# A change to a kernel

A Trainium2 kernel in raw Bass. Each change is traced through the code before it is run; then its result is given, and at the end why.

## The inputs

From the reference program:

~~~python
kernel_name = 'mk_adj_resnorm_d2_adj_128_08a8eb'
_drawn_inputs = setup_inputs
def setup_inputs(seed: int = 0):
    np.random.seed(seed)
    _w = jnp.asarray
    def _rec_inputs():
        import jax
        import jax.numpy as jnp
        _gk = jax.random.key(seed)
        x = -0.000929 + 1 * jax.random.normal(jax.random.fold_in(_gk, 1), (2708, 128), jnp.float32)
        _w = (1.0 + jnp.arange(2708, dtype=jnp.float32)) ** -0.5
        _w = _w / _w.mean()
        _pij = jnp.clip(0.00590842 * _w[:, None] * _w[None, :], 0.0, 1.0)
        _a = jax.random.uniform(jax.random.fold_in(_gk, 2), (2708, 2708)) < _pij
        _af = _a.astype(jnp.float32)
        adj = _af
        return x, adj
    x, adj = _rec_inputs()
    def _L0_gnn_setup():
        import jax, jax.numpy as jnp
        import numpy as np
        N, D = (8192, 128)
        EDGE_PROB = 0.005
        COS_EPS = 1e-08
        key = jax.random.key(seed)
        kx, ka = jax.random.split(key)
        x = jax.random.normal(kx, (N, D), dtype=jnp.float32)
        adj = (jax.random.uniform(ka, (N, N)) < EDGE_PROB).astype(jnp.float32)
        return {'t': jnp.float32(0.0), 'x': x, 'adj': adj, 'alpha': jnp.float32(0.5), 'beta': jnp.float32(1.0)}
    _L0_gnn_all = _L0_gnn_setup()
    _L0_gnn_in = {k: v for k, v in _L0_gnn_all.items() if k in ('t', 'alpha', 'beta', )}
    del _L0_gnn_all
    def _L1_gnn_setup():
        import jax, jax.numpy as jnp
        import numpy as np
        N_NODE = 4096
        N_FEA_IN = 128
        N_FEA_OUT = 128
        key = jax.random.key(seed)
        k_x, k_a, k_w, k_att = jax.random.split(key, 4)
        stdv_w = 1.0 / np.sqrt(N_FEA_OUT)
        stdv_a = 1.0 / np.sqrt(2 * N_FEA_OUT)
        X = jax.random.normal(k_x, (N_NODE, N_FEA_IN), dtype=jnp.float32)
        A = jax.random.uniform(k_a, (N_NODE, N_NODE), dtype=jnp.float32)
        W = jax.random.uniform(k_w, (N_FEA_IN, N_FEA_OUT), minval=-stdv_w, maxval=stdv_w, dtype=jnp.float32)
        a = jax.random.uniform(k_att, (1, 2 * N_FEA_OUT), minval=-stdv_a, maxval=stdv_a, dtype=jnp.float32)
        return {'X': X, 'A': A, 'W': W, 'a': a}
    _L1_gnn_all = _L1_gnn_setup()
    _L1_gnn_in = {k: v for k, v in _L1_gnn_all.items() if k in ('W', 'a', )}
    del _L1_gnn_all
    return {
        "x": x,
        "adj": adj,
        "L0_gnn_t": _L0_gnn_in["t"],
        "L0_gnn_alpha": _L0_gnn_in["alpha"],
        "L0_gnn_beta": _L0_gnn_in["beta"],
        "L1_gnn_W": _L1_gnn_in["W"],
        "L1_gnn_a": _L1_gnn_in["a"],
    }
def setup_inputs(seed=0):
    import zlib
    import numpy as np
    out = dict(_drawn_inputs(seed))
    spreads = {}
    factors = {}
    for name, (base, spread) in spreads.items():
        noise = np.random.default_rng([zlib.crc32(name.encode()), seed]).standard_normal(out[name].shape)
        drawn = base * np.exp(spread * noise) if base else spread * noise
        out[name] = jnp.asarray(drawn.astype(out[name].dtype))
    for name, factor in factors.items():
        out[name] = (out[name] * factor).astype(out[name].dtype)
    return out
~~~

## The kernel

This version passes the check below. Parts that the changes do not touch are left out, as marked.

~~~python
from contextlib import ExitStack
import concourse.bass as bass
from concourse import mybir
P = 128
N = 2708
T = 22
NP = T * P
D = 128
LAST = N - (T - 1) * P
CH = [(c * 452, min(452, N - c * 452)) for c in range(6)]
NC = len(CH)
GRP = [(g * 4, min(4, T - g * 4)) for g in range(6)]
# ... lines 13 to 15 left out
NU = len(UNITS)
XS = 1024.0
SLOPE = 0.01
# ... lines 19 to 22 left out
RW = 452
LN_EXP_SET = 6
WN = 2
DS = WN + 1
# ... lines 27 to 32 left out
LOROWS = 96
# ... lines 34 to 38 left out
AX = mybir.AxisListType
# ... lines 40 to 44 left out
I32 = mybir.dt.int32
class Waiting:
    def __init__(self, eng):
        self.eng = eng
        self.met = {}
    def wait_ge(self, sem, value):
        if value > self.met.get(id(sem), 0):
            self.met[id(sem)] = value
            self.eng.wait_ge(sem, value)
    def covered(self):
        return dict(self.met)
    def only(self, met):
        self.met = dict(met)
# ... lines 58 to 61 left out
    def step(self, ins):
        self.n += 1
        ins.then_inc(self.sem, 1)
        return self.n
def rows_of(t):
    return P if t < T - 1 else LAST
def adj_resnorm2_kernel(nc, x, adjT, alpha, beta, W, a, rowk, out):
    with ExitStack() as ctx:
        def sb(name, shape, dt=F32):
            return ctx.enter_context(nc.sbuf_tensor(name, shape, dt))
        def sem(name):
            return ctx.enter_context(nc.semaphore(name))
        AT = sb("AT", [P, T, NP], FP8)
        AW = sb("AW", [P, 3, WN, N], FP8)
        FR = sb("FR", [P, 4256])
        EM = sb("EM", [P, T * D // 2])
        R1 = sb("R1", [P, R1N])
        X = sb("X", [P, NP])
        AO = sb("AO", [P, NP])
        XN = sb("XN", [P, NP])
        Wt = sb("Wt", [P, D])
        ident = sb("ident", [P, P])
        ac = sb("ac", [P, 2])[:, :]
        sm = sb("sm", [P, 22])
        st = sb("st", [P, 13, T])
        flag = sb("flag", [1, 1], I32)
        ln = sb("ln", [P, 24])
        ring = sb("ring", [P, 6, RW])
        TL = sb("TL", [P, 2 * RW])
# ... lines 91 to 102 stand in the diff
        XWb = [RF[:, 768 + q * 256:1024 + q * 256] for q in range(2)]
        Wrep, WTs = RF[:, 1280:1536], RF[:, 1536:1664]
        racc = [RF[:, 1920 + T * q:1920 + T * (q + 1)] for q in range(2)]
        wk = RF[:, 2008:2008 + 6 * T].rearrange("p (q t) -> p q t", q=6)
        parts = RF[:, 2140:2140 + 3 * T // 2].bitcast(BF16).rearrange("p (q t) -> p q t", q=3)
        PSALL = ctx.enter_context(nc.psum_tensor("PSALL", [P, 8, 512], F32))
        X3 = X[:, :].rearrange("p (t d) -> p t d", t=T)
        AO3 = AO[:, :].rearrange("p (t d) -> p t d", t=T)
        xh = AO[:, 0:NP // 2].bitcast(BF16).rearrange("p (t d) -> p t d", t=T)
        xl = AO[:, NP // 2:NP].bitcast(BF16).rearrange("p (t d) -> p t d", t=T)
        Mb = R1[:, 0:NP]
        AOT = R1[:, NP:2 * NP]
        ES = R1[:, 2 * NP:3 * NP]
        Fp = [R1[:, 3 * NP + q * RW:3 * NP + (q + 1) * RW].bitcast(BF16) for q in range(6)]
# ... lines 117 to 121 left out
        AWflat = AW[:, :, :, :].rearrange("p s q n -> p (s q n)").bitcast(BF16)
        rcb = R1[:, 0:2 * NP].rearrange("p (q n) -> p q n", q=2)
        rb = R1[:, 0:NP]
        cb = XN[:, :]
        Cb = [R1[:, 5632:7040].bitcast(BF16), R1[:, 7040:8448].bitcast(BF16),
              AWflat[:, 0:2816], AWflat[:, 2816:5632]]
        w88 = FR[:, 2312:2312 + T * NB // 2].bitcast(BF16).rearrange("p (t k) -> p t k", t=T)
        thr = FR[:, 3312:3312 + 2 * T].rearrange("p (q t) -> p q t", q=2)
        above_all, below_all = thr[:, 1, :], thr[:, 0, :]
        e_bias = FR[:, 3356:3356 + T]
        Rw = FR[:, 3378:3378 + WN * T].rearrange("p (q t) -> p q t", q=WN)
        r01w = FR[:, 3422:3422 + WN * T].rearrange("p (q t) -> p q t", q=WN)
# ... lines 134 to 139 stand in the diff
        r01n = FR[:, 4120:4120 + T]
        lhl = FR[:, 4144:4144 + T].bitcast(BF16).rearrange("p (q t) -> p q t", q=2)
        ncs, first_col = FR[:, 4170:4170 + T], FR[:, 4192:4192 + T]
        sU = R1[:, 8448:8448 + T * T].rearrange("p (t b) -> p t b", t=T)
        mLU = R1[:, 8932:8932 + T * T].bitcast(BF16).rearrange("p (t k) -> p t k", t=T)
# ... lines 145 to 151 stand in the diff
        DEN0 = N
        NDEN = T + 2 * DS
        den_f = R1[:, DEN0:DEN0 + T * P]
        den_f3 = den_f.rearrange("p (t j) -> p t j", t=T)
        den_w = R1[:, DEN0:DEN0 + NDEN * P].rearrange("p (t j) -> p t j", t=NDEN)
        den_h = R1[:, DEN0:DEN0 + NDEN * P].bitcast(BF16).rearrange("p (t j c) -> p t j c", t=NDEN, c=2)
        RB1 = DEN0 + NDEN * P
        erb = R1[:, RB1:RB1 + N]
        emptied = EM[:, :].bitcast(BF16)
        sums = [FR[0:NB, q * RW:(q + 1) * RW] for q in range(3)]
        tab = R1[:, RB1 + N:RB1 + N + N // 2].bitcast(BF16)
        rest = RB1 + N + N // 2
        cb3 = cb.rearrange("p (t j) -> p t j", t=T)
        pairs = [RF[:, 0:2 * RW], RF[:, 2 * RW:4 * RW], FR[:, 1408:1408 + 2 * RW], RF[:, 4 * RW:6 * RW]]
        NZ = 4
        tL = [R1[:, rest:rest + 2 * RW], TL[:, :]]
        XWh = X[:, :].bitcast(BF16).rearrange("p (t d c) -> p t d c", t=T, c=2)
# ... lines 169 to 173 left out
        tiny = sm[:, 9:10]
# ... lines 175 to 181 left out
        c99, isempty = rs, FR[:, 4216:4216 + T]
# ... lines 183 to 192 left out
        s_const, s_norm, s_xlrest = sem("s_const"), sem("s_norm"), sem("s_xlrest")
# ... lines 194 to 198 left out
        s_dve, s_dve2, s_top, s_up, s_bcol = (sem(n) for n in ("s_dve", "s_dve2", "s_top", "s_up", "s_bcol"))
# ... lines 200 to 213 left out
        s_cball, s_cbc, s_mask, s_count, s_win, s_tabs, s_pick, s_ebias, s_tabh, s_tab = (
            sem(n) for n in ("s_cball", "s_cbc", "s_mask", "s_count", "s_win", "s_tabs", "s_pick", "s_ebias",
                             "s_tabh", "s_tab"))
        s_denz, s_dene, s_denb = sem("s_denz"), sem("s_dene"), sem("s_denb")
        s_num, s_ln, s_sub, s_att1, s_alo, s_y, s_xws = (
            sem(n) for n in ("s_num", "s_ln", "s_sub", "s_att1", "s_alo", "s_y", "s_xws"))
        s_empty, s_emptymm, s_rbm, s_erb, s_c99, s_ends, s_negc, s_ncs = (
            sem(n) for n in ("s_empty", "s_emptymm", "s_rbm", "s_erb", "s_c99", "s_ends", "s_negc", "s_ncs"))
# ... lines 222 to 229 left out
        V, S, G, TE = nc.vector, nc.scalar, nc.gpsimd, nc.tensor
        CONST, ID_OK, PC_OK = 14, 2, 4
# ... lines 232 to 250 left out
        def halves_of(v):
            both = z_of(v).bitcast(BF16).rearrange("p (n c) -> p n c", c=2)
            return both[:, :, 1], both[:, :, 0]
        NV = NU // 2
        LAG = 3
        WIN = 5
        FIRST = 4
# ... lines 258 to 287 left out
        def _(eng):
# ... lines 289 to 343 left out
            met = gp.covered()
# ... lines 345 to 431 left out
        def _(eng):
# ... lines 433 to 446 left out
            def attention(shifted):
# ... lines 448 to 466 left out
                for c in range(0, NC, 2):
                    c0, w = CH[c]
# ... lines 469 to 475 left out
            met = av.covered()
# ... lines 477 to 484 left out
            for k, (t0, nt) in enumerate(SL):
                av.wait_ge(s_xp, 3 * k + 1)
                av.wait_ge(s_bcol, 1)
                S.activation(X3[:, t0:t0 + nt, :], X3[:, t0:t0 + nt, :], ACT.Identity, scale=sig).then_inc(s_xs, 1)
# ... lines 489 to 493 left out
            for t in range(T):
                S.activation(emptied[:, t * P:(t + 1) * P], ident[:, :], ACT.Copy, scale=isempty[:, t:t + 1]).then_inc(s_wE, 1)
            def xw_part(part, g):
                t0, nb = PAIR[g]
                w, h = nb * P, g % 2
                if part == "rows":
# ... lines 500 to 502 left out
                    S.activation(x1T[h][:, 0:w], PSALL[:, 4, 0:w], ACT.Copy).then_inc(s_x1Tc, 1)
                else:
# ... lines 505 to 512 left out
                    S.activation(XWb[h], PSALL[:, 4, 256:256 + w], ACT.Copy).then_inc(s_xwc, 1)
# ... lines 514 to 539 left out
            S.activation(l_w, srow, ACT.Exp, scale=SLOPE).then_inc(s_lexp, 1)
            av.wait_ge(s_lexp, 1)
            S.activation(lhl[:, 0, :], l_w, ACT.Copy).then_inc(s_lexp, 1)
            row_sum(0, T - 3)
            def spread_out(n):
                t0, nb = GRP[CORDER[n]]
                av.wait_ge(s_cball, n + 1)
                S.activation(cb[:, t0 * P:(t0 + nb) * P], PSALL[:, CBANK[CORDER[n]], 0:nb * P], ACT.Copy).then_inc(s_cbc, 1)
            av.wait_ge(s_sU, 1)
            S.activation(sU, sU, ACT.Exp).then_inc(s_eU, 1)
# ... lines 550 to 552 left out
            S.activation(w88[:, :, 0:T], wU, ACT.Copy).then_inc(s_whi, 1)
# ... lines 554 to 557 left out
            reg = {}
            def den_exp(jt, wide):
                if not wide:
                    av.wait_ge(s_win, WIN)
                    reg["wide"] = eng.value_load(win[0:1, T + jt:T + jt + 1], min_val=0, max_val=1)
                met = av.covered()
                with eng.If(reg["wide"] == wide):
                    av.wait_ge(s_denz, 3 * (jt + 1))
                    s = T + jt % 2 * DS
                    part = den_w[:, 0:T, :] if wide else den_w[:, s:s + DS, :]
                    S.activation(part, part, ACT.Exp).then_inc(s_dene, 1)
                av.only(met)
            def sums_out(c):
                c0, w = CH[c]
                av.wait_ge(s_blocks, c + 1)
                if c >= 3:
                    av.wait_ge(s_sel, c - 2)
                S.activation(sums[c % 3][:, 0:w], PSALL[0:NB, c, 0:w], ACT.Copy).then_inc(s_sums, 1)
            def table_high(c):
                c0, w = CH[c]
                av.wait_ge(s_sel, c + 1)
                S.activation(tab[:, c0:c0 + w], PSALL[:, c, 0:w], ACT.Copy).then_inc(s_tabh, 1)
            sums_out(0)
            sums_out(1)
            table_high(0)
            sums_out(2)
            table_high(1)
            sums_out(3)
# ... lines 586 to 617 stand in the diff
                S.activation(xpY[:, t0:t0 + nb, 0, :], PSALL[:, g, 0:nb * P].rearrange("p (b d) -> p b d", b=nb),
                             ACT.Identity, scale=up_y).then_inc(s_yhi, 1)
        @block.vector
        def _(eng):
            dv = Waiting(eng)
            own = Chain(s_dve)
            def scale_of(n, source, factor, up, down):
                dv.wait_ge(s_scale, 2 * n + 1)
                k = own.step(V.tensor_reduce(top, source[0], AX.X, ALU.max))
                dv.wait_ge(own.sem, k)
                V.tensor_scalar(top, top, 1e-30, None, ALU.max).then_inc(s_top, 1)
# ... lines 629 to 632 left out
            for h, (t0, nt) in enumerate(((0, 11), (11, 11))):
                dv.wait_ge(s_square, h + 1)
                V.tensor_reduce(sq[:, t0:t0 + nt], xx[:, t0:t0 + nt, :], AX.X, ALU.add).then_inc(s_sq, 1)
# ... lines 636 to 640 left out
            def split_low(g):
# ... lines 642 to 644 left out
                V.tensor_tensor(xnl[:, sl], PSALL[:, g % 2, 0:nb * P], xnh[:, sl], ALU.subtract).then_inc(s_xnl, 1)
# ... lines 646 to 652 left out
            V.tensor_tensor(xl[:, 0:4, :], X3[:, 0:4, :], xh[:, 0:4, :], ALU.subtract).then_inc(s_xlfirst, 1)
            V.tensor_reduce(pm, nrm, AX.X, ALU.max).then_inc(s_pm, 1)
# ... lines 655 to 667 left out
            def maxima():
                for u, (jt, c) in enumerate(UNITS):
# ... lines 670 to 676 left out
                    V.scalar_tensor_tensor(z, PSALL[0:rows, 6 + u % 2, 0:w], bcol[0:rows, :],
                                           AT[0:rows, jt, c0:c0 + w], ALU.mult, ALU.mult).then_inc(s_maxz, 1)
# ... lines 679 to 684 left out
                for t in range(T):
# ... lines 686 to 688 left out
                    V.tensor_reduce(eal[0:cols, :], PSALL[0:cols, 6, 0:P], AX.X, ALU.max).then_inc(s_maxz, 1)
# ... lines 690 to 694 left out
            def attention(shifted):
# ... lines 696 to 698 left out
                for u in range(NU + 4):
                    if u < NU:
# ... lines 701 to 709 left out
                        if c == 0:
                            dv.wait_ge(s_deg, 2 * jt + 1)
                            for e1, t0, t1 in ((P, 0, T - 1), (LAST, T - 1, T)):
                                V.tensor_tensor(deg[0:e1, t0:t1], deg[0:e1, t0:t1], PSALL[0:e1, b, DEG + t0:DEG + t1],
                                                ALU.add).then_inc(s_deg, 1)
# ... lines 715 to 736 left out
                for c in range(1, NC, 2):
                    c0, w = CH[c]
# ... lines 739 to 745 left out
            met = dv.covered()
# ... lines 747 to 859 left out
            def valued(kind, k):
                dv.wait_ge(s_dve2, k)
# ... lines 862 to 864 left out
            def in_order(kind, dst):
# ... lines 866 to 868 left out
                dv.wait_ge(s_dve2, k)
                k = own.step(V.tensor_tensor(wk[:, 1, :], wk[:, 1, :], ps[:, 3, :], ALU.add))
                dv.wait_ge(s_dve2, k)
                return V.tensor_tensor(dst, wk[:, 1, :], ps[:, 4, :], ALU.add)
            def place(kind):
# ... lines 874 to 876 left out
                dv.wait_ge(s_dve2, k)
                return wk[:, 5, :], ps[:, 1, :]
            for it in range(T):
# ... lines 880 to 888 left out
                dv.wait_ge(s_dve2, down_ok)
                V.scalar_tensor_tensor(h, PSALL[0:m, it % 4, 0:D], rn[0:m, it:it + 1], AO3[0:m, it, :],
                                       ALU.mult, ALU.add).then_inc(s_tail, 1)
                dv.wait_ge(s_tail, TAIL * it + 1)
                V.scalar_tensor_tensor(h, PSALL[0:m, it % 4, D:2 * D], rn[0:m, it:it + 1], h,
                                       ALU.mult, ALU.add).then_inc(s_tail, 1)
# ... lines 895 to 899 left out
            V.tensor_tensor(srow[:, T - 1:T], srow[:, T - 1:T], no_node, ALU.add).then_inc(s_padr, 1)
            V.memset(both, 0.0).then_inc(s_both, 1)
            rank_steps([(0, T - 5)])
            dv.wait_ge(s_padr, 1)
            V.tensor_scalar(r01n, srow, SLOPE, None, ALU.mult).then_inc(s_padr, 1)
            dv.wait_ge(s_both, 1)
            for p0, k0, n in ((0, 0, 2), (LOROWS, 0, 1), (2 * T, 2 * T, 2)):
                V.tensor_tensor(both[:, p0:p0 + n * T].rearrange("p (q k) -> p q k", q=n),
                                ident[:, k0:k0 + T].unsqueeze(1).broadcast_to([P, n, T]),
                                ident[:, k0 + T:k0 + 2 * T].unsqueeze(1).broadcast_to([P, n, T]), ALU.add).then_inc(s_both, 1)
# ... lines 910 to 917 left out
            dv.wait_ge(s_dve2, k)
            V.tensor_scalar(c99, cs, 1.0 - SLOPE, None, ALU.mult).then_inc(s_c99, 1)
            V.tensor_scalar(ncs, cs, -1.0, None, ALU.mult).then_inc(s_ncs, 1)
            V.tensor_scalar(negc, cs, SLOPE - 1.0, None, ALU.mult).then_inc(s_negc, 1)
            x_, y_ = place(1)
            V.tensor_tensor(idx[:, 1, :], x_, y_, ALU.add).then_inc(s_idxc, 1)
            dv.wait_ge(s_lexp, 2)
            V.tensor_tensor(lhl[:, 1, :], l_w, lhl[:, 0, :], ALU.subtract).then_inc(s_padr, 1)
# ... lines 926 to 932 left out
            V.tensor_tensor(sU, per_node(srow), per_tile(above_all), ALU.subtract).then_inc(s_sU, 1)
# ... lines 934 to 942 left out
            V.tensor_tensor(w88[:, :, T:2 * T], wU, w88[:, :, 0:T], ALU.subtract).then_inc(s_w88, 1)
            rank_steps([(0, T - 2), (0, T - 1)])
            V.scalar_tensor_tensor(e_bias, above_all, is_u, own_tile, ALU.mult, ALU.add).then_inc(s_ebias, 1)
# ... lines 946 to 948 left out
            k = own.step(V.tensor_scalar(first_col, n_below, slot0, 1.0 / P, ALU.add, ALU.mult))
            V.tensor_scalar(nf, n_below, -1.0, float(N), ALU.mult, ALU.add).then_inc(s_win, 1)
            dv.wait_ge(s_dve2, k)
            k = own.step(V.tensor_scalar(first_col, first_col, MAGIC, None, ALU.add))
            dv.wait_ge(s_win, 1)
            V.tensor_tensor(nf, nf, n_above, ALU.subtract).then_inc(s_win, 1)
            dv.wait_ge(s_dve2, k)
            first_ok = own.step(V.tensor_scalar(first_col, first_col, -MAGIC, float(P), ALU.add, ALU.mult))
            dv.wait_ge(s_win, 2)
            k = own.step(V.tensor_scalar(kind_, nf, P + 0.5, None, ALU.is_gt))
            V.tensor_scalar(widef, nf, WN * P + 0.5, None, ALU.is_gt).then_inc(s_win, 1)
# ... lines 960 to 967 stand in the diff
                c0, w = CH[c]
                dv.wait_ge(s_emptymm, c + 1)
                V.scalar_tensor_tensor(rb[:, c0:c0 + w], rb[:, c0:c0 + w], 1.0 - SLOPE, PSALL[:, EBANK[c], 0:w],
                                       ALU.mult, ALU.add).then_inc(s_rbm, 1)
            split_ok = thirds(0)
            settle(0)
            hots(0)
            valued(0, split_ok)
            places(0)
            dv.wait_ge(s_dve2, first_ok)
            oh_ok = own.step(V.tensor_tensor(oh, per_tile(base), per_node(first_col), ALU.is_equal))
# ... lines 979 to 982 left out
            V.scalar_tensor_tensor(tabs[:, 0, 0, :], x_, float(-N), y_, ALU.add, ALU.add).then_inc(s_tabs, 1)
# ... lines 984 to 986 left out
            dv.wait_ge(s_dve2, oh_ok)
            def window_rows(j0, j1, done):
                J = j1 - j0
                parts_ = prod[:, 0:4 * J * T].rearrange("p (k j b) -> p k j b", k=4, j=J)
                k = own.step(V.tensor_tensor(parts_, oh[:, j0:j1, :].unsqueeze(1).broadcast_to([P, 4, J, T]),
                                             tabs[:, :, :, :].rearrange("p v q t -> p (v q) t").unsqueeze(2).broadcast_to([P, 4, J, T]),
                                             ALU.mult))
                dv.wait_ge(s_dve2, k)
                k = own.step(V.tensor_reduce(picked[:, :, j0:j1], parts_, AX.X, ALU.add))
                dv.wait_ge(s_dve2, k)
                V.tensor_scalar(idxw[:, :, j0:j1], picked[:, 0:2, j0:j1], float(N), None, ALU.add).then_inc(s_idxw, 1)
                k = own.step(V.tensor_tensor(outside[:, :, j0:j1], picked[:, 2:4, j0:j1],
                                             above_all[:, j0:j1].unsqueeze(1).broadcast_to([P, WN, J]), ALU.is_gt))
                dv.wait_ge(s_dve2, k)
                V.scalar_tensor_tensor(Rw[:, :, j0:j1], outside[:, :, j0:j1], EMPTY, picked[:, 2:4, j0:j1],
                                       ALU.mult, ALU.add).then_inc(s_pick, 1)
# ... lines 1003 to 1010 stand in the diff
                dv.wait_ge(s_cbc, 6)
# ... lines 1012 to 1033 stand in the diff
                with eng.If(where["wide"] == 1):
                    if jt:
                        dv.wait_ge(s_num, 6 * jt)
                    dv.wait_ge(s_cbc, 6)
                    dv.wait_ge(s_padr, 2)
                    V.tensor_tensor(den_f3, cb3[:, jt, :].unsqueeze(1).broadcast_to([P, T, P]),
                                    srow.unsqueeze(2).broadcast_to([P, T, P]), ALU.add).then_inc(s_denz, 1)
                    dv.wait_ge(s_denz, 3 * jt + 1)
                    V.tensor_tensor(den_f3, den_f3, r01n.unsqueeze(2).broadcast_to([P, T, P]), ALU.max).then_inc(s_denz, 2)
                    dv.wait_ge(s_dene, jt + 1)
                    V.tensor_tensor(den_h[:, 0:T, :, 0], den_f3, den_h[:, 0:T, :, 1], ALU.subtract).then_inc(s_denb, 2)
                dv.only(met)
            def table(c):
                c0, w = CH[c]
                dv.wait_ge(s_tabh, c + 1)
                V.scalar_tensor_tensor(tab[:, c0:c0 + w], tab[:, c0:c0 + w], tab_part, PSALL[:, c, 0:w],
                                       ALU.mult, ALU.add).then_inc(s_tab, 1)
            window_rows(0, FIRST, 2)
            den_scores(0)
            table(0)
            table(1)
            den_halves(0)
# ... lines 1056 to 1075 stand in the diff
            def attention_low(v):
# ... lines 1077 to 1094 stand in the diff
                c0, w = wide_of(p)
                w1 = CH[2 * p + 1][1]
                dv.wait_ge(s_y, NV - 3 + p + 1)
                if w == 2 * RW:
                    V.tensor_tensor(YT[:, c0:c0 + w].rearrange("p (q w) -> p q w", q=2), PSALL[:, 2 * p:2 * p + 2, 0:RW],
                                    erb[:, c0:c0 + w].rearrange("p (q w) -> p q w", q=2), ALU.mult).then_inc(s_YTd, 2)
                else:
                    for c in (2 * p, 2 * p + 1):
                        c0, w = CH[c]
                        V.tensor_tensor(YT[:, c0:c0 + w], PSALL[:, c, 0:w], erb[:, c0:c0 + w], ALU.mult).then_inc(s_YTd, 1)
            V.memset(orow, 1.0)
# ... lines 1106 to 1109 left out
            dv.wait_ge(s_dve2, k)
# ... lines 1111 to 1113 left out
            for g, (t0, nb) in enumerate(GRP):
                dv.wait_ge(s_yhi, g + 1)
                V.scalar_tensor_tensor(xpY[:, t0:t0 + nb, 1, :], PSALL[:, g, 0:nb * P].rearrange("p (b d) -> p b d", b=nb), up_y,
                                       xpY[:, t0:t0 + nb, 0, :], ALU.mult, ALU.subtract).then_inc(s_ylo, 1)
            for it in range(T):
# ... lines 1119 to 1124 left out
                V.scalar_tensor_tensor(h, ps[:, 0:D], down_y[0:m, :], AO3[0:m, it, :], ALU.mult, ALU.add).then_inc(s_tail1, 1)
                dv.wait_ge(s_tail1, TAIL * it + 1)
                V.scalar_tensor_tensor(h, ps[:, D:2 * D], down_y[0:m, :], h, ALU.mult, ALU.add).then_inc(s_tail1, 1)
# ... lines 1128 to 1132 left out
        def _(eng):
            pe = Waiting(eng)
            def scale_of(n, bank):
                pe.wait_ge(s_pm, n + 1)
                pe.wait_ge(s_const, ID_OK)
                TE.transpose(PSALL[0:1, bank, 0:P], pm, ident[:, :]).then_inc(s_scale, 1)
                pe.wait_ge(s_top, n + 1)
                pe.wait_ge(s_const, CONST)
                TE.matmul(PSALL[:, bank, 0:1], orow, top, start=True, stop=True).then_inc(s_scale, 1)
            pe.wait_ge(s_const, CONST)
# ... lines 1143 to 1161 left out
            def maxima():
# ... lines 1163 to 1167 left out
                for t in range(T):
# ... lines 1169 to 1171 left out
                    TE.transpose(PSALL[0:cols, 6, 0:P], Mb[:, t * P:t * P + cols], ident[:, :]).then_inc(s_maxT, 1)
# ... lines 1173 to 1211 left out
            met = pe.covered()
# ... lines 1213 to 1280 left out
            TE.matmul(PSALL[:, 4, 256:258], WTs, ac, start=True, stop=True).then_inc(s_wT, 1)
# ... lines 1282 to 1320 left out
            def block_sums(c):
                c0, w = CH[c]
                pe.wait_ge(s_w88, 3)
                pe.wait_ge(s_idxc, 1)
                pe.wait_ge(s_cbc, c + 1)
                if c >= 4:
                    pe.wait_ge(s_rbm, c)
                for t in range(T):
                    m = TE.matmul(PSALL[0:NB, c, 0:w], w88[:, t, :], AT[:, t, c0:c0 + w], start=(t == 0), stop=(t == T - 1))
                m.then_inc(s_blocks, 1)
# ... lines 1331 to 1338 left out
            def empties(c):
                c0, w = CH[c]
# ... lines 1341 to 1343 left out
                pe.wait_ge(s_win, 2)
                if c >= 3:
                    pe.wait_ge(s_rbm, c - 2)
                TE.matmul(PSALL[:, EBANK[c], 0:w], onesb, emptied[:, c0:c0 + w], start=True, stop=True).then_inc(s_emptymm, 1)
            def both_parts(c):
                c0, w = CH[c]
                pe.wait_ge(s_sums, c + 1)
                pe.wait_ge(s_both, 4)
                TE.matmul(PSALL[:, c, 0:w], both[0:NB, :], sums[c % 3][:, 0:w], start=True, stop=True).then_inc(s_sel, 1)
# ... lines 1353 to 1358 left out
            TE.matmul(PSALL[:, 7, 0:T - 1], lasts[:, 0, :], ncs[:, 0:T - 1], start=True, stop=True).then_inc(s_ends, 1)
            TE.matmul(PSALL[:, 7, T - 1:T], lasts[:, 1, :], ncs[:, T - 1:T], start=True, stop=True).then_inc(s_ends, 1)
            TE.matmul(PSALL[:, 7, T:2 * T], selr, ncs, start=True, stop=True).then_inc(s_ends, 1)
# ... lines 1362 to 1364 left out
            for t in range(T):
                rows = rows_of(t)
                m = TE.matmul(PSALL[:, 7, 64:64 + 2 * T], onesb[0:rows, :], mLU[0:rows, t, :], start=(t == 0), stop=(t == T - 1))
            m.then_inc(s_count, 1)
            block_sums(0)
            col_sums(0, T - 2)
            col_sums(0, T - 1)
            block_sums(1)
            both_parts(0)
            for c in range(3):
                empties(c)
            block_sums(2)
            both_parts(1)
            ordered(0)
            block_sums(3)
# ... lines 1380 to 1443 stand in the diff
                    pe.wait_ge(s_pad, 2)
                for q in range(nb):
                    m = TE.transpose(PSALL[:, g, q * P:(q + 1) * P], YT[:, (t0 + q) * P:(t0 + q + 1) * P], ident[:, :])
                m.then_inc(s_YTT, 1)
            scale_of(1, 6)
            def output(it, jt):
                return TE.matmul(PSALL[:, out_bank[it], 0:2 * D], AT[:, jt, it * P:(it + 1) * P], xpY[:, jt, :, :].rearrange("p c d -> p (c d)"),
                                 start=(jt == 0), stop=(jt == T - 1))
            for g, (t0, nb) in enumerate(GRP):
                pe.wait_ge(s_ylo, g + 1)
                for it in range(2):
# ... lines 1455 to 1495 left out
~~~

## The check

Each version is built for the chip and then run in the instruction-level simulator with its race detector on. The run must end, and the outputs must be finite and agree with the reference within bounds. A version can fail by a data race, a semaphore race, a deadlock, NaN or inf, wrong values, a read of memory that it has not written, or a refusal by the build. The simulator fills memory that was never written with NaN and refuses most reads of bytes that still belong to an earlier tile. The race detector takes semaphore waits and drains, with what follows from them, as order. Queue order serves between TensorE's matmuls and transposes, except in the row-tile case below; on another engine it does not order a compute instruction's write after an earlier compute instruction's read, whatever the distance. It also counts as data races, when nothing orders them, two engines on one PSUM bank and 32-partition quadrant, reads included; two matmuls from different row tiles of one tiling mode into one bank and quadrant; and two Pool instructions in which different Q7 cores both read or both write the same 16 partitions, the cores being counted from each operand's start partition. A wait on an engine's compute instruction covers its earlier compute instructions. Most reads of SBUF or PSUM bytes last written under another tensor's name are refused, padding included.

## Change 1, to the kernel above

~~~diff
--- before.py
+++ after.py
@@ -91,12 +91,13 @@
         hb = ring[:, 0:HB, 0:D]
         U = sb("U", [P, P], BF16)
         ones = sb("ones", [P, 1], BF16)
+        both = sb("both", [P, P])[:, :]
         iota = sb("iota", [P, P], BF16)
         idx = sb("idx", [P, 4, T], U32)
         kc = sb("kc", [P, 5 + T])
         tab_part, is_u, e_cap, slot0, no_node = (kc[:, q:q + 1] for q in range(5))
         own_tile = kc[:, 5:5 + T]
-        win = sb("win", [1, 2 * T], I32)
+        win = sb("win", [1, 2 * T + 1], I32)
         RF = ring[:, :, :].rearrange("p s w -> p (s w)")
         hc = RF[:, 0:2 * D].rearrange("p (q d) -> p q d", q=2)
         x1T = [RF[:, 256 + q * 256:512 + q * 256] for q in range(2)]
@@ -134,6 +135,7 @@
         idxw = FR[:, 3466:3466 + WN * T].bitcast(U32).rearrange("p (q t) -> p q t", q=WN)
         lasts = FR[:, 3568:3824].rearrange("p (q m) -> p q m", q=2)
         winf = FR[:, 3840:3840 + 3 * T].rearrange("p (q t) -> p q t", q=3)
+        any_wide = FR[:, 3840 + 3 * T:3841 + 3 * T]
         tabs = FR[:, 3920:3920 + 4 * T].rearrange("p (v q t) -> p v q t", v=2, q=2)
         picked = FR[:, 4008:4008 + 4 * T].rearrange("p (k t) -> p k t", k=4)
         outside = FR[:, 3510:3510 + WN * T].rearrange("p (q t) -> p q t", q=WN)
@@ -145,7 +147,6 @@
         wU = R1[:, 9416:9416 + T * T].rearrange("p (t b) -> p t b", t=T)
         prod = R1[:, 6292:6292 + 4 * T * T]
         oh = R1[:, 8228:8228 + T * T // 2].bitcast(BF16).rearrange("p (j b) -> p j b", j=T)
-        both = RF[:, 1408:1408 + P]
         rhs = R1[:, 2816:2816 + T * NV5 * T // 2].bitcast(BF16).rearrange("p (t q b) -> p t q b", t=T, q=NV5)
         ohl = R1[:, 4026:4026 + T * P // 2].bitcast(BF16).rearrange("p (t j) -> p t j", t=T)
         ohh = RF[:, 2264:2264 + T * T // 2].bitcast(BF16).rearrange("p (t b) -> p t b", t=T)
@@ -586,32 +587,50 @@
             den_exp(0, 0)
             den_exp(0, 1)
             table_high(2)
-            sums_out(4)
-            table_high(3)
-            sums_out(5)
-            table_high(4)
-            table_high(5)
             def attention_exp(v):
                 av.wait_ge(s_c99, 1)
                 av.wait_ge(s_sub, v + 1)
                 S.activation(z_of(v), z_of(v), ACT.Exp, bias=c99[:, v // 3:v // 3 + 1]).then_inc(s_att1, 1)
-            for v in range(NV):
-                jt, cp = v // 3, v % 3
-                for q in range(2):
-                    av.wait_ge(s_num, 2 * v + q + 1)
-                    if v >= 2:
-                        av.wait_ge(s_sub, v - 1)
-                    av.wait_ge(s_const, CONST)
-                    S.activation(tL[v % 2][:, q * RW:(q + 1) * RW], PSALL[:, 6 + q, 0:RW], ACT.Ln, bias=tiny).then_inc(s_ln, 1)
-                if v:
-                    attention_exp(v - 1)
-                if cp == 1 and jt + 1 < T:
-                    den_exp(jt + 1, 0)
-                if cp == 2 and jt + 1 < T:
-                    den_exp(jt + 1, 1)
-                if v == 6:
-                    S.activation(erb, rb[:, 0:N], ACT.Exp, scale=SLOPE / (1.0 - SLOPE)).then_inc(s_erb, 1)
-            attention_exp(NV - 1)
+            def den_exp_small(jt):
+                av.wait_ge(s_denz, 3 * (jt + 1))
+                s = T + jt % 2 * DS
+                S.activation(den_w[:, s:s + DS, :], den_w[:, s:s + DS, :], ACT.Exp).then_inc(s_dene, 1)
+            def layer1(general):
+                for v in range(NV):
+                    jt, cp = v // 3, v % 3
+                    for q in range(2):
+                        av.wait_ge(s_num, 2 * v + q + 1)
+                        if v >= 2:
+                            av.wait_ge(s_sub, v - 1)
+                        av.wait_ge(s_const, CONST)
+                        S.activation(tL[v % 2][:, q * RW:(q + 1) * RW], PSALL[:, 6 + q, 0:RW], ACT.Ln, bias=tiny).then_inc(s_ln, 1)
+                    if v == 0:
+                        table_high(3)
+                        sums_out(4)
+                    if v:
+                        attention_exp(v - 1)
+                    if general:
+                        if cp == 1 and jt + 1 < T:
+                            den_exp(jt + 1, 0)
+                        if cp == 2 and jt + 1 < T:
+                            den_exp(jt + 1, 1)
+                    elif cp == 1 and jt + 1 < T:
+                        den_exp_small(jt + 1)
+                    if v == 1:
+                        sums_out(5)
+                        table_high(4)
+                        table_high(5)
+                    if v == 6:
+                        S.activation(erb, rb[:, 0:N], ACT.Exp, scale=SLOPE / (1.0 - SLOPE)).then_inc(s_erb, 1)
+                attention_exp(NV - 1)
+            reg["any"] = eng.value_load(win[0:1, 2 * T:2 * T + 1], min_val=0, max_val=1)
+            met = av.covered()
+            with eng.If(reg["any"] == 0):
+                layer1(False)
+            av.only(met)
+            with eng.Else():
+                layer1(True)
+            av.only(met)
             av.wait_ge(s_up, 2)
             for g, (t0, nb) in enumerate(GRP):
                 av.wait_ge(s_YTT, g + 1)
@@ -960,8 +979,10 @@
             dv.wait_ge(s_win, 3)
             dv.wait_ge(s_dve2, k)
             V.tensor_tensor(kind_, kind_, widef, ALU.add).then_inc(s_win, 1)
+            k = own.step(V.tensor_reduce(any_wide, widef, AX.X, ALU.max))
             dv.wait_ge(s_win, 4)
-            V.tensor_copy(win[0:1, :], winf[0:1, 1:3, :].rearrange("p q t -> p (q t)")).then_inc(s_win, 1)
+            dv.wait_ge(s_dve2, k)
+            V.tensor_copy(win[0:1, :], FR[0:1, 3840 + T:3841 + 3 * T]).then_inc(s_win, 1)
             V.memset(tabs[:, 0, 1, T - 1:T], 0.0).then_inc(s_tabs, 1)
             V.memset(tabs[:, 1, 1, T - 1:T], EMPTY).then_inc(s_tabs, 1)
             def without_empty(c):
@@ -1003,8 +1024,23 @@
                 dv.wait_ge(s_pick, done - 1)
                 V.tensor_scalar(r01w[:, :, j0:j1], Rw[:, :, j0:j1], SLOPE, None, ALU.mult).then_inc(s_pick, 1)
             where = {}
+            def small_scores(jt):
+                s = T + jt % 2 * DS
+                if jt >= 2:
+                    dv.wait_ge(s_num, 6 * (jt - 1))
+                dv.wait_ge(s_pick, 2 if jt < FIRST else 4)
+                V.tensor_scalar(den_w[:, s, :], cb3[:, jt, :], e_bias[:, jt:jt + 1], e_cap, ALU.add, ALU.min).then_inc(s_denz, 1)
+                for q in range(WN):
+                    V.tensor_scalar(den_w[:, s + 1 + q, :], cb3[:, jt, :], Rw[:, q, jt:jt + 1], r01w[:, q, jt:jt + 1],
+                                    ALU.add, ALU.max).then_inc(s_denz, 1)
+            def small_halves(jt):
+                s = T + jt % 2 * DS
+                dv.wait_ge(s_dene, jt + 1)
+                V.tensor_tensor(den_h[:, s + 1:s + DS, :, 0], den_w[:, s + 1:s + DS, :], den_h[:, s + 1:s + DS, :, 1],
+                                ALU.subtract).then_inc(s_denb, 1)
+                V.tensor_tensor(den_h[LOROWS:P, s, :, 1], den_w[LOROWS:P, s, :], den_h[LOROWS:P, s, :, 1],
+                                ALU.subtract).then_inc(s_denb, 1)
             def den_scores(jt):
-                s = T + jt % 2 * DS
                 dv.wait_ge(s_win, WIN)
                 dv.wait_ge(s_pick, 2 if jt < FIRST else 4)
                 dv.wait_ge(s_ebias, 1)
@@ -1012,22 +1048,12 @@
                 where["wide"] = eng.value_load(win[0:1, T + jt:T + jt + 1], min_val=0, max_val=1)
                 met = dv.covered()
                 with eng.If(where["wide"] == 0):
-                    if jt >= 2:
-                        dv.wait_ge(s_num, 6 * (jt - 1))
-                    V.tensor_scalar(den_w[:, s, :], cb3[:, jt, :], e_bias[:, jt:jt + 1], e_cap, ALU.add, ALU.min).then_inc(s_denz, 1)
-                    for q in range(WN):
-                        V.tensor_scalar(den_w[:, s + 1 + q, :], cb3[:, jt, :], Rw[:, q, jt:jt + 1], r01w[:, q, jt:jt + 1],
-                                        ALU.add, ALU.max).then_inc(s_denz, 1)
+                    small_scores(jt)
                 dv.only(met)
             def den_halves(jt):
-                s = T + jt % 2 * DS
                 met = dv.covered()
                 with eng.If(where["wide"] == 0):
-                    dv.wait_ge(s_dene, jt + 1)
-                    V.tensor_tensor(den_h[:, s + 1:s + DS, :, 0], den_w[:, s + 1:s + DS, :], den_h[:, s + 1:s + DS, :, 1],
-                                    ALU.subtract).then_inc(s_denb, 1)
-                    V.tensor_tensor(den_h[LOROWS:P, s, :, 1], den_w[LOROWS:P, s, :], den_h[LOROWS:P, s, :, 1],
-                                    ALU.subtract).then_inc(s_denb, 1)
+                    small_halves(jt)
                 dv.only(met)
             def den_all(jt):
                 met = dv.covered()
@@ -1056,20 +1082,12 @@
             den_all(0)
             for c in range(3, NC):
                 without_empty(c)
-            table(2)
-            window_rows(FIRST, T, 4)
-            table(3)
-            table(4)
-            table(5)
             def attention_scores(v):
                 c0, w = wide_of(v)
                 dv.wait_ge(s_negc, 1)
                 dv.wait_ge(s_rbm, 6)
                 dv.wait_ge(s_ln, 2 * v + 2)
-                if v < NZ:
-                    dv.wait_ge(s_tab, NC)
-                    dv.wait_ge(s_win, WIN)
-                else:
+                if v >= NZ:
                     dv.wait_ge(s_y, v - NZ + 1)
                 V.scalar_tensor_tensor(z_of(v), rb[:, c0:c0 + w], negc[:, v // 3:v // 3 + 1], tL[v % 2][:, 0:w],
                                        ALU.max, ALU.subtract).then_inc(s_sub, 1)
@@ -1077,18 +1095,41 @@
                 high, lower = halves_of(v)
                 dv.wait_ge(s_att1, v + 1)
                 V.tensor_tensor(lower, z_of(v), high, ALU.subtract).then_inc(s_alo, 1)
-            for v in range(NV):
-                jt, cp = v // 3, v % 3
-                attention_scores(v)
-                if v:
-                    attention_low(v - 1)
-                if cp == 0 and jt + 1 < T:
-                    den_scores(jt + 1)
-                if cp == 1 and jt + 1 < T:
-                    den_halves(jt + 1)
-                if cp == 2 and jt + 1 < T:
-                    den_all(jt + 1)
-            attention_low(NV - 1)
+            def layer1(general):
+                for v in range(NV):
+                    jt, cp = v // 3, v % 3
+                    attention_scores(v)
+                    if v:
+                        attention_low(v - 1)
+                    if jt + 1 < T:
+                        if general:
+                            if cp == 0:
+                                den_scores(jt + 1)
+                            if cp == 1:
+                                den_halves(jt + 1)
+                            if cp == 2:
+                                den_all(jt + 1)
+                        else:
+                            if cp == 0:
+                                small_scores(jt + 1)
+                            if cp == 1:
+                                small_halves(jt + 1)
+                    if v == 0:
+                        table(3)
+                        window_rows(FIRST, T, 4)
+                    if v == 1:
+                        table(4)
+                        table(5)
+                attention_low(NV - 1)
+            table(2)
+            where["any"] = eng.value_load(win[0:1, 2 * T:2 * T + 1], min_val=0, max_val=1)
+            met = dv.covered()
+            with eng.If(where["any"] == 0):
+                layer1(False)
+            dv.only(met)
+            with eng.Else():
+                layer1(True)
+            dv.only(met)
             dv.wait_ge(s_sub, NV)
             dv.wait_ge(s_erb, 1)
             for p in range(3):
@@ -1380,64 +1421,94 @@
             for c in range(3, NC):
                 empties(c)
             both_parts(2)
-            block_sums(4)
-            both_parts(3)
-            block_sums(5)
-            both_parts(4)
-            both_parts(5)
-            reg = {}
-            def num(v):
+            reg, kinds = {}, {}
+            def small_sums(v, tiles):
                 jt, s = v // 3, T + v // 3 % 2 * DS
-                pair = [(6 + q, *CH[2 * (v % 3) + q]) for q in range(2)]
-                pe.wait_ge(s_win, WIN)
+                for h in range(2):
+                    b, (c0, w) = 6 + h, CH[2 * (v % 3) + h]
+                    if v and 0 in tiles:
+                        pe.wait_ge(s_ln, 2 * v - 1 + h)
+                    for q in tiles:
+                        for part in (1, 0):
+                            TE.matmul(PSALL[:, b, 0:w], den_h[:, s + 1 + q, :, part], AW[:, jt % 3, q, c0:c0 + w],
+                                      start=(q == 0 and part == 1), stop=False)
+            def table_sums(v):
+                s = T + v // 3 % 2 * DS
+                for h in range(2):
+                    b, (c0, w) = 6 + h, CH[2 * (v % 3) + h]
+                    TE.matmul(PSALL[:, b, 0:w], den_h[:, s, :, 1], tab[:, c0:c0 + w], start=False, stop=True).then_inc(s_num, 1)
+            def wide_sums(v):
+                for h in range(2):
+                    b, (c0, w) = 6 + h, CH[2 * (v % 3) + h]
+                    if v:
+                        pe.wait_ge(s_ln, 2 * v - 1 + h)
+                    for t in range(T):
+                        for part in (1, 0):
+                            m = TE.matmul(PSALL[:, b, 0:w], den_h[:, t, :, part], AT[:, t, c0:c0 + w],
+                                          start=(t == 0 and part == 1), stop=(t == T - 1 and part == 0))
+                    m.then_inc(s_num, 1)
+            def num(v, general):
+                jt = v // 3
                 if v % 3 == 0:
-                    reg["kind"] = eng.value_load(win[0:1, jt:jt + 1], min_val=0, max_val=2)
+                    kinds[jt] = eng.value_load(win[0:1, jt:jt + 1], min_val=0, max_val=2)
                 pe.wait_ge(s_denb, 2 * (jt + 1))
                 pe.wait_ge(s_AW[jt % 3], 16 * WN * (jt // 3 + 1))
                 pe.wait_ge(s_rbm, NC)
-                pe.wait_ge(s_tab, NC)
-                def sums_of(tiles):
-                    for h, (b, c0, w) in enumerate(pair):
-                        if v:
-                            pe.wait_ge(s_ln, 2 * v - 1 + h)
-                        for q in range(tiles):
-                            for part in (1, 0):
-                                TE.matmul(PSALL[:, b, 0:w], den_h[:, s + 1 + q, :, part], AW[:, jt % 3, q, c0:c0 + w],
-                                          start=(q == 0 and part == 1), stop=False)
-                        TE.matmul(PSALL[:, b, 0:w], den_h[:, s, :, 1], tab[:, c0:c0 + w],
-                                  start=False, stop=True).then_inc(s_num, 1)
-                met = pe.covered()
-                with eng.If(reg["kind"] == 0):
-                    sums_of(1)
-                pe.only(met)
-                with eng.If(reg["kind"] == 1):
-                    sums_of(2)
-                pe.only(met)
-                with eng.If(reg["kind"] == 2):
-                    for h, (b, c0, w) in enumerate(pair):
-                        if v:
-                            pe.wait_ge(s_ln, 2 * v - 1 + h)
-                        for t in range(T):
-                            for part in (1, 0):
-                                m = TE.matmul(PSALL[:, b, 0:w], den_h[:, t, :, part], AT[:, t, c0:c0 + w],
-                                              start=(t == 0 and part == 1), stop=(t == T - 1 and part == 0))
-                        m.then_inc(s_num, 1)
-                pe.only(met)
-            for v in range(NV + LAG):
-                if v < NV:
-                    num(v)
-                if v >= LAG:
-                    p = v - LAG
-                    jt, high, lower = p // 3, *halves_of(p)
-                    pe.wait_ge(s_alo, p + 1)
-                    pe.wait_ge(s_xws, 3 * (jt + 1))
-                    for q in range(2):
-                        c = 2 * (p % 3) + q
-                        part_of = slice(q * RW, q * RW + CH[c][1])
-                        for k, (part, att) in enumerate(((1, high), (1, lower), (0, high))):
-                            m = TE.matmul(PSALL[:, c, 0:CH[c][1]], XWh[:, jt, :, part], att[:, part_of],
-                                          start=(jt == 0 and k == 0), stop=(jt == T - 1 and k == 2))
-                    m.then_inc(s_y, 1)
+                pe.wait_ge(s_tab, min(2 * v + 2, NC))
+                if general:
+                    met = pe.covered()
+                    with eng.If(kinds[jt] == 2):
+                        wide_sums(v)
+                    pe.only(met)
+                    with eng.If(kinds[jt] == 1):
+                        small_sums(v, (0, 1))
+                        table_sums(v)
+                    pe.only(met)
+                    with eng.If(kinds[jt] == 0):
+                        small_sums(v, (0,))
+                        table_sums(v)
+                    pe.only(met)
+                else:
+                    small_sums(v, (0,))
+                    met = pe.covered()
+                    with eng.If(kinds[jt] == 1):
+                        small_sums(v, (1,))
+                    pe.only(met)
+                    table_sums(v)
+            def xw_product(p):
+                jt, high, lower = p // 3, *halves_of(p)
+                pe.wait_ge(s_alo, p + 1)
+                pe.wait_ge(s_xws, 3 * (jt + 1))
+                for q in range(2):
+                    c = 2 * (p % 3) + q
+                    part_of = slice(q * RW, q * RW + CH[c][1])
+                    for k, (part, att) in enumerate(((1, high), (1, lower), (0, high))):
+                        m = TE.matmul(PSALL[:, c, 0:CH[c][1]], XWh[:, jt, :, part], att[:, part_of],
+                                      start=(jt == 0 and k == 0), stop=(jt == T - 1 and k == 2))
+                m.then_inc(s_y, 1)
+            def layer1(general):
+                for v in range(NV + LAG):
+                    if v == 2:
+                        both_parts(5)
+                    if v < NV:
+                        num(v, general)
+                    if v == 0:
+                        both_parts(3)
+                        block_sums(4)
+                    if v == 1:
+                        block_sums(5)
+                        both_parts(4)
+                    if v >= LAG:
+                        xw_product(v - LAG)
+            pe.wait_ge(s_win, WIN)
+            reg["any"] = eng.value_load(win[0:1, 2 * T:2 * T + 1], min_val=0, max_val=1)
+            met = pe.covered()
+            with eng.If(reg["any"] == 0):
+                layer1(False)
+            pe.only(met)
+            with eng.Else():
+                layer1(True)
+            pe.only(met)
             for g, (t0, nb) in enumerate(GRP):
                 pe.wait_ge(s_YTd, min(NC, ((t0 + nb) * P - 1) // CH[0][1] + 1))
                 if g == 5:
~~~

### Trace

**Step 1. The diff, hunk by hunk.**
- Tiles: `both` becomes an fp32 [P,P] tensor of its own, and `win` grows from 44 to 45 int32.
- FR: new `any_wide` at FR[3906:3907].
- RF: the alias `both = RF[:, 1408:1536]` goes.
- ACT: `table_high(3..5)` and `sums_out(4,5)` move into `layer1`, after Ln of v=0 and v=1. A branch on `win[2T]` picks a small or a general loop.
- DVE window flags: a `tensor_reduce` into `any_wide`, and a 45-element copy into `win`.
- DVE scores: bodies are factored into `small_scores` and `small_halves`.
- DVE tables: `table(3..5)` and `window_rows(FIRST,T,4)` move inside v=0 and v=1. `attention_scores` loses its waits on `s_tab` NC and `s_win` WIN.
- PE: `both_parts(3..5)` and `block_sums(4,5)` move inside v=0..2. `num` waits `s_tab` min(2v+2, 6), and the small path splits its sums around an If.

**Step 2. New operands.** `winf` covers FR[3840:3906], `any_wide` is 3906, and `tabs` starts at 3920, so they are disjoint. The copy source `3840 + T:3841 + 3 * T` is 3862:3907, which is 45 elements and equals 2T+1. The reduce reads `widef` after `dv.wait_ge(s_win, 3)`. The copy waits on that reduce through `dv.wait_ge(s_dve2, k)`. Column 44 of `win` therefore holds the maximum of the wide flags, 0 or 1.

**Step 3. Space.** Growth is 512+4 bytes per partition. The printed tensors other than R1 come to about 153,100 bytes. R1 must reach 10354+904 = 11258 words, or 45,032 bytes, giving about 198,200 against about 212,900 usable. R1N and some declarations may be left out, but the printed sum leaves over 14 KB.

**Step 4. Is `win` read before it is written?** DVE ran `dv.wait_ge(s_win, WIN)` in `den_scores(0)`, outside its If. ACT ran it in `den_exp(0, 0)`, also outside. PE has its own `pe.wait_ge(s_win, WIN)`. WIN=5 matches the increments nf, nf, widef, kind, copy. All three engines read one value and take the same branch.

**Step 5. Deadlock, first trips of the small path.**
- Before the loop, ACT's `table_high(2)` needs s_sel 3. PE gives it in `both_parts(2)`, after `empties(3..5)` with s_rbm 1, 2, 3.
- PE v=0: num(0) needs s_denb 2, s_rbm 6 and s_tab 2, all from DVE code ahead of its loop. s_num reaches 2. `both_parts(3)` needs s_sums 4, given before ACT's loop; s_sel is 4. `block_sums(4)` takes s_blocks to 5.
- ACT v=0: Ln twice gives s_ln 2. `table_high(3)` has s_sel 4, giving s_tabh 4. `sums_out(4)` has s_blocks 5 and s_sel 2, giving s_sums 5.
- DVE v=0: scores(0) gives s_sub 1. `small_scores(1)` takes s_denz to 6. `table(3)` takes s_tab to 4, then comes the second window.
- PE v=1: num(1) needs s_tab 4 and s_ln 1, 2. Then `block_sums(5)` gives s_blocks 6, and `both_parts(4)` with s_sums 5 gives s_sel 5.
- ACT v=1: Ln, exp(0) on s_sub 1, and `den_exp_small(1)` on s_denz 6 giving s_dene 2. `sums_out(5)` gives s_sums 6, and `table_high(4)` uses s_sel 5. `table_high(5)` needs s_sel 6.
- PE v=2 runs `both_parts(5)` before num(2), so s_sel reaches 6.
- DVE v=1: scores(1), low(0), halves(1) on s_dene 2, then `table(4)` and `table(5)`, so s_tab is 6. num(2) wants 6.

The chain closes. The general path places the moved calls the same way, and its `den_exp` pair gives the same count.

**Step 6. Middle and last trips.** At v=9 `small_scores(4)` waits s_pick 4, given at v=0, and s_num 18, given by num(8). Its slot, that of jt=2, is then free. For jt=4 the gather needs the second index window, produced at v=0. The Pool lines are left out, but tiles 0 to 3 use the first window. At v=65 `jt + 1 < T` is false, and ACT's trailing exp(65) and DVE's low(65) feed PE at v=68.

**Step 7. Are table columns read early?** num(v) reads chunks 2(v%3) and 2(v%3)+1: 0,1 at s_tab 2, then 2,3 at 4, then 4,5 at 6. Later writes to `tab` fall in other columns. This is ordered.

**Step 8. The removed waits in `attention_scores`.** Does z(0..3) overwrite anything live? z(0) is presumably RF[0:904], z(1) RF[904:1808], z(2) FR[1408:2312] and z(3) RF[1808:2712]. Late readers are `both_parts` (`both`, `sums` at FR[0:1356]) and `block_sums` (`w88` from FR 2312). The old `both` lay under z(1), while the new tensor does not. Earlier DVE accesses such as `wk` and `ohh` precede s_denb and s_rbm. PE waits for those, then s_num, s_ln and `dv.wait_ge(s_ln, 2 * v + 2)` carry the order to DVE. The removed order is replaced.

**Step 9. The moved window rows.** `prod` uses R1[6292:7876] and `oh` R1[8228:8470], both under `erb` R1[6292:9000]. Could ACT write `erb` too soon? At v=6 it follows attention_exp(5), which waits s_sub 6. That DVE instruction comes after the v=0 window, and a wait on an engine's compute instruction covers its earlier compute instructions. The den slots end at 6292, short of `prod`. tL[0] starts at 10354, beyond `tab`.

**Step 10. PSUM.** num uses banks 6 and 7, while the moved sums use 3, 4 and 5. Before num(0), s_rbm 6 covers DVE's reads, and s_denb covers ACT's copies since DVE waited s_cbc 6. `block_sums(4)` and `(5)` keep s_cbc and s_rbm. `both_parts(c)` overwrites bank c after s_sums c+1. The y products begin at v=3, after s_tab 6, so no table reader remains on banks 0 to 5.

**Step 11. Accumulation.** Does splitting sums between banks 6 and 7 lose data? Each bank gets start=True once (q=0, part 1), then additions, then the table with stop=True. The Trainium skill's PSUM page limits a start's clearing to its own bank and quadrants, so alternating the banks is harmless. `s_ln` 2v-1+h precedes each start. kind 1 adds tile 1 before `table_sums`, and kind 2 cannot occur when `any` is 0.

**Step 12. Small-body waits.** `small_scores(1)` has no s_ebias or s_cbc wait, but `den_scores(0)` took both unconditionally. Slot reuse from jt=2 waits s_num 6(jt-1). `small_halves` waits s_dene jt+1.

**Step 13. Builder.** `only(met)` emits nothing between If and Else. `kinds` keeps 22 loaded values alive, and the printed lines do not show the register policy. No fault follows from that.

**Step 14. Weighing.** No fault is established. The riskiest new access is z(1) and its successors being written while `both_parts(4,5)` still run. The separate `both` tensor closes it, with `pe.wait_ge(s_tab, min(2 * v + 2, NC))` ordering the rest. The remaining doubt lies in registers and unseen Pool lines. The forecast is a pass.

Verdict before the run: it passes the check (chance of passing: 77 in 100).

### Result

The version deadlocked.

~~~text
DeadlockException: Deadlock detected!
simulate(): machine quiescent with 57 timeline(s) still parked — deadlock:
  core 0 I-105: parked on SemWait { wait: SyncWait { sync_type: semaphore, id: 255, ant_name: Some("s_fin"), wait_mode: sem_ge_imm, wait_value: Some(1), wait_reg: None }, receive_overhead_ns: 0 }
  core 0 I-1292: parked on SemWait { wait: SyncWait { sync_type: semaphore, id: 253, ant_name: Some("s_tail1"), wait_mode: sem_ge_imm, wait_value: Some(4), wait_reg: None }, receive_overhead_ns: 35 }
  core 0 I-25912: parked on SemWait { wait: SyncWait { sync_type: semaphore, id: 149, ant_name: Some("s_pm"), wait_mode: sem_ge_imm, wait_value: Some(2), wait_reg: None }, receive_overhead_ns: 29 }
[cut]
~~~

## Trying a fix

In the shown part of the cut message, a wait asks for `s_pm` 2, the wait of PE's `scale_of(1, 6)`. PE's loop and `YT` transposes lie before it, so `layer1` closed on DVE too. DVE likely stands at `dv.wait_ge(s_dve2, k)` after `V.memset(orow, 1.0)`, short of `s_pm`. `window_rows` calls `own.step` three times. The change puts that call in `layer1`, built once under `eng.If` and once under `eng.Else()`. `Chain.step` counts at build time, so `self.n` rises by 6 while either run increments the semaphore by 3. Later targets are 3 too high, as are the Else body's own. `dv.only(met)` restores waits, not this count. A repair must start both branches from one count; restoring it keeps the branches. ACT's and PE's printed branches use no `step`.

~~~diff
--- before.py
+++ after.py
@@ -1125,7 +1125,9 @@
             where["any"] = eng.value_load(win[0:1, 2 * T:2 * T + 1], min_val=0, max_val=1)
             met = dv.covered()
+            steps_before = own.n
             with eng.If(where["any"] == 0):
                 layer1(False)
             dv.only(met)
+            own.n = steps_before
             with eng.Else():
                 layer1(True)
~~~

Both branches now start at one `own.n` and each adds three, so every target inside the Else body and after it equals the increments that run. No instruction, wait or byte of space is added. The risk is a second fault that the deadlock hid: a race in the tail. Steps 8 to 10 ordered the accesses of the moved table calls, so a pass is likely. Chance of passing: 88 in 100.

The patched version passed the check.

The pass confirms the build-time count as the fault; the patched version was not run on a chip. The patch cures it: `own.n = steps_before` makes the counted targets reachable in either branch, adds no order and keeps every part of the change. That VectorE stood at the wait after `V.memset(orow, 1.0)` was a guess across left-out lines, and no run names it.

## Why change 1 failed

The rule comes from `Chain.step`: `self.n += 1` acts when Python traces the call, while the semaphore rises only when the instruction runs, so two exclusive branches that step one chain must start from the same count. Before the change `window_rows(FIRST, T, 4)` stood outside any If and was traced once, so count and semaphore agreed. A chip would hang too, since the value is unreachable; the Trainium skill's page on debugging hangs names unsatisfiable semaphore waits as a cause.

The trace in hindsight. No step followed `own.n`. Step 5 ran the cross-engine counts through the first trips and step 6 through some middle and last ones, but neither reached VectorE's counted waits after the loop, and "The chain closes" covered named stage semaphores alone. Its sentence on the general path is true of where the calls stand and of the `den_exp` count, but that path, traced second, does not close.

Step 9 treated the moved `window_rows` only as memory traffic. Step 13, "`only(met)` emits nothing between If and Else", looked at one piece of build-time state and missed the other. Step 14 then placed the remaining doubt in registers and unseen Pool lines, while the fault was in printed VectorE code, and its forecast of a pass was wrong; the patched version passed with that one count restored.

The tacit assumption was that `own` counts executed instructions. The printed conditional bodies of `den_scores`, `den_halves` and the wide score path had no `own.step`, so the earlier branches never tested it. The space total of step 3 and the table counts of step 7 recount correctly.

To carry over. When a change traces one body under both If and Else, list every Python counter of run-time increments that the body advances, and check that it is restored between the branches, as the record of waits is. Compare the count after the branches with the increments that each branch really makes; under a lone If, the path that skips the body counts as a branch too.
